# A change to a kernel

A Trainium2 kernel in raw Bass. Each change is traced through the code before it is run; then its result is given, and at the end why.

## The inputs

From the reference program:

~~~python
kernel_name = 'mk_lm_tower_d1_tok_ids512_r4_6ac916'
~~~

The reference program's inputs, by name, type and shape:

~~~text
x: int32 [8, 1024]
L0_tok_fine_embed_w: float32 [25000, 64]
L0_tok_coarse_embed_w: float32 [64, 64]
L0_tok_loc_to_cluster_w: float32 [64, 25000]
L0_tok_loc_to_cluster_b: float32 [64]
L0_attn_w_q: float32 [128, 128]
L0_attn_b_q: float32 [128]
L0_attn_w_k: float32 [128, 128]
L0_attn_b_k: float32 [128]
L0_attn_w_v: float32 [128, 128]
L0_attn_b_v: float32 [128]
L0_attn_g_q: float32 [128]
L0_attn_be_q: float32 [128]
L0_attn_g_k: float32 [128]
L0_attn_be_k: float32 [128]
L0_attn_w_o: float32 [128, 128]
L0_attn_b_o: float32 [128]
L0_ffn_router_w: float32 [64, 128]
L0_ffn_w1: float32 [512, 128]
L0_ffn_b1: float32 [512]
L0_ffn_w2: float32 [128, 512]
L0_ffn_b2: float32 [128]
~~~

## The kernel

This version passes the check below. Parts that the changes do not touch are left out, as marked.

~~~python
import concourse.bass as bass
from concourse import mybir
from contextlib import ExitStack
F32 = mybir.dt.float32
BF16 = mybir.dt.bfloat16
I32 = mybir.dt.int32
U32 = mybir.dt.uint32
ALU = mybir.AluOpType
ACT = mybir.ActivationFunctionType
AX = mybir.AxisListType
P = 128
BATCH, SEQ, DIM = 8, 1024, 128
HEADS = 8
HD = DIM // HEADS
HALF = DIM // 2
CLUSTERS = 64
EXPERTS = 64
# ... lines 18 to 21 left out
QSCALE = float(DIM) ** -0.5
WAYS = 4
SLOTS = 2
TILES = 4
CHUNK = TILES * P
ITERS = BATCH * SEQ // (CHUNK * WAYS)
PER_BATCH = SEQ // CHUNK
BANK = 512
HALVES = SEQ // BANK
TOKT = SEQ // P
PARTS = 3
# ... lines 33 to 42 stand in the diff
          w_o, b_o, router_t, w1_t, b1_c, w2_t, b2, out):
    qk_parts = nc.dram_tensor("qk_parts", (BATCH, 2, PARTS, P, SEQ), BF16).ap()
    v_rows = nc.dram_tensor("v_rows", (BATCH, P, TOKT, HEADS * VW), F32).ap()
    h_rows = nc.dram_tensor("h_rows", (ITERS, WAYS, P, TILES * DIM), F32).ap()
    o_cols = nc.dram_tensor("o_cols", (BATCH, GROUPS, P, SEQ), F32).ap()
    inv_l = nc.dram_tensor("inv_l", (BATCH * HEADS, SEQ), F32).ap()
    ctx = ExitStack()
# ... lines 50 to 55 stand in the diff
        c["ones"] = keep("ones", [P, P], BF16)
        c["expert_ids"] = keep("expert_ids", [P, EXPERTS])
        c["neg_half"] = keep("neg_half", [P, 2 * TILES])
        c["w_qkv"] = keep("w_qkv", [P, 3 * DIM])
        c["bias"] = keep("bias", [BIAS_ROWS, 5 * DIM])
        c["bias_parts"] = keep("bias_parts", [BIAS_ROWS, 5 * DIM], BF16)
        c["cluster_b"] = keep("cluster_b_sb", [P, CLUSTERS])
        c["coarse_w"] = keep("coarse_w_sb", [CLUSTERS, HALF])
        c["gain"] = keep("gain", [P, 2])
        c["shift"] = keep("shift", [P, 2])
        c["w_o"] = keep("w_o_sb", [P, DIM])
        c["router"] = keep("router_sb", [P, EXPERTS])
        c["w1"] = keep("w1_sb", [P, FFN])
        c["b1"] = keep("b1_sb", [P, FK])
        c["w2"] = keep("w2_sb", [P, FK, DIM])
        c["carry"] = keep("carry", [P, EXPERTS])
# ... lines 72 to 86 stand in the diff
    engine.wait_ge(sem, 1)
    engine.wait_ge(sem, n)
def add_bias(nc, c, dst, first, width):
    src = c["bias_parts"][:, first:first + width].unsqueeze(1).to_broadcast([BIAS_ROWS, BANK // width, width])
    nc.tensor.matmul(dst.rearrange("p (t n) -> p t n", n=width), c["ones"][0:BIAS_ROWS, :], src, start=True, stop=False)
def by_head(o_cols):
    return o_cols.rearrange("b g (h x) n -> (b g h) x n", x=HP)
def in_pieces(rows, piece):
    return rows.rearrange("r (s n) -> r s n", n=piece)
def preset(engine, sem, n):
    engine.sem_inc(sem, n)
def setup(nc, ctx, c, x_idx, cluster_b, coarse_w, w_q, b_q, w_k, b_k, w_v, b_v, g_q, be_q, g_k, be_k,
          w_o, b_o, router_t, w1_t, b1_c, w2_t, b2):
    made = ctx.enter_context(nc.semaphore("constants_made"))
    idx_int = ctx.enter_context(nc.sbuf_tensor("expert_ids_int", [P, EXPERTS], I32))
    idx_pad = ITERS * WAYS * TILES
    def rows(v, n=P):
        return v.rearrange("(a n) -> a n", a=1).to_broadcast([n, v.shape[0]])
    def column(v):
        return v.rearrange("(p a) -> p a", a=1)
    loads = [(c["w_qkv"][:, 0:DIM], w_q), (c["w_qkv"][:, DIM:2 * DIM], w_k), (c["w_qkv"][:, 2 * DIM:], w_v),
             (c["bias"][:, 0:DIM], rows(b_q, BIAS_ROWS)), (c["bias"][:, DIM:2 * DIM], rows(b_k, BIAS_ROWS)),
             (c["bias"][:, 2 * DIM:3 * DIM], rows(b_v, BIAS_ROWS)), (c["bias"][:, 3 * DIM:4 * DIM], rows(b_o, BIAS_ROWS)),
# ... lines 110 to 116 left out
    with nc.Block() as block:
        @block.sync
        def _(sp):
# ... lines 120 to 122 left out
        def _(pool):
# ... lines 124 to 131 left out
            nc.gpsimd.affine_select(out=c["ident"][:, :], in_=c["ident"][:, :], compare_op=ALU.not_equal, fill=1.0,
                                    base=0, pattern=[[-1, P]], channel_multiplier=1).then_inc(made, 1)
            nc.gpsimd.affine_select(out=c["later"][:, :], in_=c["later"][:, :], compare_op=ALU.is_ge, fill=1.0,
# ... lines 135 to 141 stand in the diff
            return [ctx.enter_context(nc.sbuf_tensor(f"{name}{w}", shape, dt)) for w in range(WAYS)]
        def sem(name):
            return ctx.enter_context(nc.semaphore("a_" + name))
        def way_sems(name):
            return [sem(f"{name}{w}") for w in range(WAYS)]
        idx = ways("idx", [P, TILES], I32)
        emb = ways("emb", [P, TILES, DIM])
        logit = ways("logit", [P, TILES, CLUSTERS])
        expo = ways("expo", [P, TILES, CLUSTERS])
        neg_max = ways("a_neg_max", [P, TILES])
        inv_sum = ways("a_inv_sum", [P, TILES])
        expo_t = ways("expo_t", [CLUSTERS, CHUNK])
        h = ways("h", [P, TILES, DIM])
# ... lines 155 to 163 stand in the diff
        mv2 = ways("a_mv2", [P, TILES * 2, 2])
# ... lines 165 to 171 stand in the diff
        psQK = [ctx.enter_context(nc.psum_tensor(f"a_psQK{i}", [P, 2, BANK], F32)) for i in range(SLOTS)] * (WAYS // SLOTS)
        ones_set = sem("ones_set")
        gain_scaled = sem("gain_scaled")
        bias_split = sem("bias_split")
        bias_ready = sem("bias_ready")
        bias_rest = ctx.enter_context(nc.sbuf_tensor("bias_rest", [BIAS_ROWS, 5 * DIM], F32))
        bias_part = [ctx.enter_context(nc.sbuf_tensor(f"bias_part{n}", [BIAS_ROWS, 5 * DIM], BF16)) for n in range(PARTS)]
        idx_copied = sem("idx_copied")
        gathered = way_sems("gathered")
# ... lines 181 to 186 left out
        exp_t_done = sem("exp_t_done")
        exp_t_copied = sem("exp_t_copied")
# ... lines 189 to 195 stand in the diff
        rstd_done = sem("rstd_done")
        xn_done = sem("xn_done")
# ... lines 198 to 200 left out
        silu_t_copied = sem("silu_t_copied")
        qk_projected = sem("qk_projected")
# ... lines 203 to 209 stand in the diff
        rstd2_done = sem("rstd2_done")
        k_offset_done = sem("k_offset_done")
# ... lines 212 to 215 left out
        part0_done = sem("part0_done")
        rest1_done = sem("rest1_done")
# ... lines 218 to 224 stand in the diff
                for w in range(WAYS):
# ... lines 226 to 231 stand in the diff
                    last = nc.vector.memset(vrow[w][:, :, :, HD:VW], 1.0)
                last.then_inc(ones_set, 1)
        with nc.Block() as block:
            @block.gpsimd
            def _(pool):
                def gather(r, ways_now):
                    for w in ways_now:
# ... lines 239 to 241 left out
                        for t in range(TILES):
                            nc.gpsimd.indirect_dma_start(
                                out=emb[w][:, t, :], out_offset=None, in_=table,
# ... lines 245 to 260 left out
                def subtract_part0(r, ways_now=range(WAYS)):
                    for w in ways_now:
# ... lines 263 to 269 stand in the diff
                regather(1, range(WAYS - 1))
                root_front(0)
                regather(1, range(WAYS - 1, WAYS))
                with pool.Fori(0, ITERS - 1) as it:
# ... lines 274 to 283 left out
            def _(dve):
                def logits(r):
                    for w in range(WAYS):
                        dve.wait_ge(gathered[w], (r + 1) * 16 * TILES)
                        nc.vector.tensor_tensor(logit[w][:, :, :], emb[w][:, :, HALF:DIM],
# ... lines 289 to 306 left out
                def coarse_half(r, ways_now=range(WAYS)):
                    for w in ways_now:
# ... lines 309 to 311 left out
                        dve.wait_ge(h_stored[w], (r + 1) * 16)
# ... lines 313 to 339 left out
                def silu(r):
                    for w in range(WAYS):
                        dve.wait_ge(tanh_done, r * WAYS + w + 1)
                        nc.vector.scalar_tensor_tensor(out=sx[w][:, :, :], in0=sx[w][:, :, :], scalar=1.0,
                                                       in1=xn[w][:, :, :], op0=ALU.add, op1=ALU.mult).then_inc(silu_done, 1)
                def stats_back(r, ways_now=range(WAYS)):
                    for w in ways_now:
                        dve.wait_ge(qk_copied, r * WAYS + w + 1)
                        for t in range(TILES):
                            for a in range(2):
                                last = nc.vector.bn_stats(stat2[w][:, 2 * t + a, :], qk[w][:, t, a, :])
# ... lines 351 to 360 left out
                def norm_back(r, ways_now=range(WAYS)):
                    for w in ways_now:
# ... lines 363 to 367 left out
                        for t in range(TILES):
                            last = nc.vector.tensor_scalar(qk[w][:, t, 0, :], qk[w][:, t, 0, :], mv2[w][:, 2 * t, 0:1],
                                                           rs3[w][:, 2 * t:2 * t + 1], ALU.subtract, ALU.mult)
                        last.then_inc(q_normed, 1)
# ... lines 372 to 378 stand in the diff
                nc.vector.tensor_scalar(c["gain"][:, 0:1], c["gain"][:, 0:1], QSCALE, None, ALU.mult).then_inc(gain_scaled, 1)
                nc.vector.tensor_scalar(c["shift"][:, 0:1], c["shift"][:, 0:1], QSCALE, None, ALU.mult).then_inc(gain_scaled, 1)
# ... lines 381 to 383 left out
                nc.vector.tensor_tensor(bias_rest[:, :], c["bias"][:, :], bias_part[0][:, :], ALU.subtract).then_inc(bias_split, 1)
# ... lines 385 to 387 left out
                nc.vector.tensor_tensor(bias_part[2][:, :], bias_rest[:, :], bias_part[1][:, :], ALU.subtract).then_inc(bias_split, 1)
                dve.wait_ge(bias_split, 5)
                for n in range(PARTS):
                    row = slice(n * HP, n * HP + 1)
# ... lines 392 to 399 left out
                with dve.Fori(0, ITERS - 1) as it:
# ... lines 401 to 419 left out
                    if w:
                        norm_back(ITERS - 1, (w - 1,))
# ... lines 422 to 432 stand in the diff
            def _(act):
                def copy_fine(r):
                    for w in range(WAYS):
                        act.wait_ge(gathered[w], (r + 1) * 16 * TILES)
                        act.wait_ge(h_stored[w], (r + 1) * 16)
                        nc.scalar.activation(h[w][:, :, 0:HALF], emb[w][:, :, 0:HALF], ACT.Copy).then_inc(fine_copied, 1)
# ... lines 439 to 442 left out
                def copy_exp_t(r):
                    for w in range(WAYS):
                        act.wait_ge(exp_t_done, r * WAYS + w + 1)
                        nc.scalar.activation(expo_t[w][:, :], psA[w][0:CLUSTERS, :], ACT.Copy).then_inc(exp_t_copied, 1)
                def tanh(r, ways_now=range(WAYS)):
                    for w in ways_now:
                        act.wait_ge(xn_done, r * WAYS + w + 1)
                        nc.scalar.activation(sx[w][:, :, :], xn[w][:, :, :], ACT.Tanh, scale=0.5).then_inc(tanh_done, 1)
                def copy_silu_t(r, ways_now):
                    for w in ways_now:
                        act.wait_ge(silu_t_done, r * WAYS + w + 1)
                        nc.scalar.activation(sx_t[w][:, :], psA[w][:, :], ACT.Copy, scale=0.5).then_inc(silu_t_copied, 1)
                def copy_projected(r, ways_now):
# ... lines 456 to 461 stand in the diff
                        act.wait_ge(v_projected, n)
                        nc.scalar.activation(vrow[w][:, :, :, 0:HD],
                                             psV[w][:, :].rearrange("p (t h d) -> p t h d", t=TILES, h=HEADS),
                                             ACT.Copy).then_inc(v_copied, 1)
                def norm_k(r, ways_now=range(WAYS)):
                    for w in ways_now:
                        act.wait_ge(k_offset_done, r * WAYS + w + 1)
                        for t in range(TILES):
                            last = nc.scalar.activation(qk[w][:, t, 1, :], qk[w][:, t, 1, :], ACT.Identity,
                                                        bias=k_offset[w][:, t:t + 1], scale=rs3[w][:, 2 * t + 1:2 * t + 2])
                        last.then_inc(k_normed, 1)
                def scale_qk(r, ways_now=range(WAYS)):
                    for w in ways_now:
                        act.wait_ge(qk_t_done, r * WAYS + w + 1)
                        for a in range(2):
                            last = nc.scalar.activation(full[w][:, a, :], psQK[w][:, a, :], ACT.Identity,
                                                        bias=c["shift"][:, a:a + 1], scale=c["gain"][:, a:a + 1])
                        last.then_inc(qk_scaled, 1)
                        act.wait_ge(parts_stored[w], (r + 1) * 16 * PARTS)
                        act.wait_ge(qk_scaled, r * WAYS + w + 1 + SLOTS)
                        nc.scalar.activation(part[0][w][:, :, :], full[w][:, :, :], ACT.Copy).then_inc(part0_done, 1)
# ... lines 483 to 489 stand in the diff
                tanh(0)
                copy_silu_t(0, range(SLOTS))
                act.wait_ge(gain_scaled, 2)
                with act.Fori(0, ITERS - 1) as it:
# ... lines 494 to 515 left out
            def _(pe):
# ... lines 517 to 577 left out
                pe.wait_ge(c["weights_loaded"], 16 * len(loads))
                transpose_exp(0, alone=True)
                coarse(0, alone=True)
                pe.wait_ge(bias_ready, PARTS)
                with pe.Fori(0, ITERS - 1) as it:
# ... lines 583 to 592 left out
            def _(sp):
                def store_h(r):
                    for w in range(WAYS):
                        sp.wait_ge(coarse_scaled, r * WAYS + w + 1)
                        sp.wait_ge(fine_copied, r * WAYS + w + 1)
                        sp.dma_start(h_rows[r, w], h[w][:, :, :].rearrange("p t n -> p (t n)")).then_inc(h_stored[w], 16)
                def store_v(r):
                    for w in range(WAYS):
                        sp.wait_ge(v_copied, r * WAYS + w + 1)
                        at = w % PER_BATCH
                        sp.dma_start(v_rows[r * (WAYS // PER_BATCH) + w // PER_BATCH, :, at * TILES:(at + 1) * TILES, :],
# ... lines 604 to 610 stand in the diff
                                                  at * CHUNK:(at + 1) * CHUNK].rearrange("a p n -> p a n"),
                                         part[n][w][:, :, :]).then_inc(parts_stored[w], 16)
# ... lines 613 to 652 stand in the diff
            return ctx.enter_context(nc.sbuf_tensor(name, shape, dt))
        def ps(name, shape):
# ... lines 655 to 676 stand in the diff
        prob_free = sem("prob_free")
        max_scored = sem("max_scored")
        max_free = sem("max_free")
        split = sem("split")
        max_t_done = sem("max_t_done")
# ... lines 682 to 688 stand in the diff
        with nc.Block() as block:
            @block.sync
            def _(sp):
# ... lines 692 to 697 stand in the diff
            @block.vector
            def _(dve):
# ... lines 700 to 719 stand in the diff
                            dst = dst.rearrange("o h (t a r) -> o a (h t) r", a=P // HP, r=HP)[:, a, :, :]
                            row = a * HP + n * MAXES % HP
                            sp.dma_start(dst, mpart_t[e % 2][row:row + MAXES, n * MAXES // HP, :]).then_inc(max_loaded[e % 2], 16)
                def store(p, half):
# ... lines 724 to 752 stand in the diff
                pair(PAIRS - 1, True)
                for i in range(2):
                    sp.wait_ge(o_stored[i], 16 + 16 * BATCH * GROUPS)
                sp.wait_ge(inv_stored, 16)
            @block.tensor
# ... lines 758 to 776 stand in the diff
                    if step % TOKT == 0 and heads[0] == 0:
                        e = step // TOKT
                        if e % (SETS // 2) == 0:
                            pe.wait_ge(cleared[buf], 1)
                        pe.wait_ge(max_loaded[e % 2], (p * (SETS // 2) + e // 2 + 1) * 16 * PLACES)
                    for hh in heads:
                        unit = step * GH + hh
                        pe.wait_ge(score_free, p * PAIR * GH + 1 + max(unit - SRING + 1, 0))
                        nc.tensor.matmul(psS[unit % SRING][:, :],
                                         ks[buf][0:ROWS, GH * gb + hh, tile * P:(tile + 1) * P],
                                         qs[buf][0:ROWS, half, GH * gb + hh, :],
# ... lines 788 to 793 stand in the diff
                    for hh in range(GH):
                        last_mm = nc.tensor.matmul(psO[HP * hh:HP * hh + VW, :], vs[buf][:, tile, GH * gb + hh, :],
                                                   prob[step % PRING][:, hh, :], start=tile == 0, stop=tile == TOKT - 1)
                    last_mm.then_inc(prob_free, 1)
                def pair(p, last):
                    for step in range(PAIR):
                        ahead = step + LEAD
                        units = find_max(p, ahead) if not (last and ahead >= PAIR) else iter(())
# ... lines 802 to 807 left out
                    add_values(p, PAIR - 1)
                pe.wait_ge(out_cleared, 1)
                for step in range(LEAD):
                    for _ in find_max(0, step):
                        pass
                with pe.Fori(0, PAIRS - 1) as p:
                    pair(p, False)
# ... lines 815 to 820 stand in the diff
                        for hh in range(GH):
                            unit = step * GH + hh
# ... lines 823 to 832 stand in the diff
                        unit = step % TOKT * M_STEP + m
                        count = step * M_STEP + m
# ... lines 835 to 870 stand in the diff
def load_outputs(sp, r, w, o_cols, inv_l, inputs):
    heads = bass.ds((r * (WAYS // PER_BATCH) + w // PER_BATCH) * HEADS, HEADS)
    tokens = slice(w % PER_BATCH * CHUNK, (w % PER_BATCH + 1) * CHUNK)
    sp.dma_start(inputs["o_in"][w][:, :], by_head(o_cols)[heads, 0:HD, tokens]).then_inc(inputs["o_loaded"][w], 16)
    sp.dma_start(inputs["inv_in"][w][:, :], inv_l[heads, tokens].unsqueeze(1).to_broadcast([HEADS, HD, CHUNK])).then_inc(
        inputs["o_loaded"][w], 16)
def load_h(sp, r, w, h_rows, inputs):
    sp.dma_start(inputs["h_in"][w][:, :], h_rows[r, w]).then_inc(inputs["h_loaded"][w], 16)
def finish(nc, c, h_rows, o_cols, inv_l, inputs, out):
    ctx = ExitStack()
    with ctx:
        def ways(name, shape, dt=F32):
            return [ctx.enter_context(nc.sbuf_tensor(f"{name}{w}", shape, dt)) for w in range(WAYS)]
        def sem(name):
            return ctx.enter_context(nc.semaphore("c_" + name))
        def way_sems(name):
            return [sem(f"{name}{w}") for w in range(WAYS)]
        late_rows = 2 * HEADS
        piece = late_rows * SEQ // P
        sums = ctx.enter_context(nc.sbuf_tensor("late_sums", [P, piece], F32))
        o_in, inv_in, h_in = inputs["o_in"], inputs["inv_in"], inputs["h_in"]
        half_o = ways("half_o", [P, CHUNK])
# ... lines 893 to 901 left out
        neg_max = ways("c_neg_max", [P, TILES])
# ... lines 903 to 909 left out
        second = ways("second", [P, TILES, EXPERTS])
        chosen = ways("chosen", [P, TILES, EXPERTS], BF16)
        before = ways("before", [P, TILES, EXPERTS])
# ... lines 913 to 957 left out
        res_stored = way_sems("res_stored")
        RES_PRESET = 2 * WAYS
        with nc.Block() as block:
            @block.sync
            def _(sp):
# ... lines 963 to 982 left out
        with nc.Block() as block:
            @block.sync
            def _(sp):
                sp.dma_start(sums[:, :], in_pieces(by_head(o_cols)[BATCH * HEADS - late_rows:, HD, :], piece)).then_inc(sums_loaded, 16)
                sp.wait_ge(sums_inverted, 1)
                sp.dma_start(in_pieces(inv_l[BATCH * HEADS - late_rows:, :], piece), sums[:, :]).then_inc(inv_stored, 16)
# ... lines 989 to 996 left out
            def _(pool):
# ... lines 998 to 1012 left out
            def _(act):
# ... lines 1014 to 1017 left out
                def copy_y_t(r):
                    for w in range(WAYS):
                        act.wait_ge(y_t_done, r * WAYS + w + 1)
                        nc.scalar.activation(y_t[w][:, :], psT[w][:, 0, :], ACT.Copy).then_inc(y_t_copied, 1)
# ... lines 1022 to 1031 left out
                def store(r):
                    for w in range(WAYS):
                        act.wait_ge(res_done, r * WAYS + w + 1 + RES_PRESET)
                        at = w % PER_BATCH
# ... lines 1036 to 1051 left out
            def _(pe):
# ... lines 1053 to 1103 left out
                def count(r, ways_now):
# ... lines 1105 to 1124 left out
            def _(dve):
# ... lines 1126 to 1135 left out
                def residual(r):
                    for w in range(WAYS):
# ... lines 1138 to 1141 left out
                        nc.vector.tensor_tensor(h2[w][:, :, :], psF[w][:, :].rearrange("p (t n) -> p t n", t=TILES),
                                                h_in[w][:, :].rearrange("p (t n) -> p t n", t=TILES), ALU.add).then_inc(h2_done, 1)
# ... lines 1144 to 1164 left out
                def softmax(r):
                    for w in range(WAYS):
# ... lines 1167 to 1169 left out
                        nc.vector.tensor_reduce(neg_max[w][:, :], scores, AX.X, ALU.max, negate=True).then_inc(max_found, 1)
# ... lines 1171 to 1271 left out
def kernel(**inputs):
# ... lines 1273 to 1276 left out
    t, at, f = "L0_tok_", "L0_attn_", "L0_ffn_"
# ... lines 1278 to 1296 left out
~~~

## The check

Each version is built for the chip and then run in the instruction-level simulator with its race detector on. The run must end, and the outputs must be finite and agree with the reference within bounds. A version can fail by a data race, a semaphore race, a deadlock, NaN or inf, wrong values, a read of memory that it has not written, or a refusal by the build. The simulator fills memory that was never written with NaN and refuses most reads of bytes that still belong to an earlier tile.

## Change 1, to the kernel above

~~~diff
--- before.py
+++ after.py
@@ -33,10 +33,15 @@
 Q_TERMS = (0, 0, 1, 1, 0, 2)
 K_TERMS = (0, 1, 0, 1, 2, 0)
 DATA_ROWS = HD * len(Q_TERMS)
+PEAK_TERMS = 4
+PEAK_ROWS = HD * PEAK_TERMS
 ROWS = DATA_ROWS + PARTS
 VW = HD + 1
 GH = 4
 GROUPS = HEADS // GH
+MAXES = GH * SEQ // P // HALVES
+GROUP_LOADS = (HALVES + 1) * len(Q_TERMS) + 2 * PEAK_TERMS
+LOAD_TURNS = ((0, 1, 4), (2, 3, 5))
 HP = 32
 BIAS_ROWS = (PARTS - 1) * HP + 1
 def build(nc, x_idx, table, cluster_b, coarse_w, w_q, b_q, w_k, b_k, w_v, b_v, g_q, be_q, g_k, be_k,
@@ -50,6 +55,9 @@
     with ctx:
         def keep(name, shape, dt=F32):
             return ctx.enter_context(nc.sbuf_tensor(name, shape, dt))
+        until_finish = ExitStack()
+        def keep_stack(name, shape, dt=F32):
+            return until_finish.enter_context(nc.sbuf_tensor(name, shape, dt))
         c = {name: ctx.enter_context(nc.semaphore(name)) for name in ("idx_loaded", "weights_loaded")}
         c["ident"] = keep("ident", [P, P])
         c["later"] = keep("later", [P, P], BF16)
@@ -72,15 +80,26 @@
         c["idx_all"] = keep("idx_all", [P, (ITERS + 1) * WAYS * TILES], I32)
         loads = setup(nc, ctx, c, x_idx, cluster_b, coarse_w, w_q, b_q, w_k, b_k, w_v, b_v, g_q, be_q, g_k, be_k,
                       w_o, b_o, router_t, w1_t, b1_c, w2_t, b2)
-        stacks = {name: ctx.enter_context(nc.semaphore("b_" + name + "0")) for name in ("loaded", "cleared")}
-        stacks["qs"] = keep("qs0", [ROWS, HALVES, HEADS, BANK], BF16)
-        stacks["ks"] = keep("ks0", [ROWS, HEADS, SEQ], BF16)
-        stacks["vs"] = keep("vs0", [P, TOKT, HEADS, VW])
-        embed(nc, c, loads, table, qk_parts, v_rows, h_rows, stacks)
         inputs = {name: [keep(f"{name}{w}", [P, CHUNK]) for w in range(WAYS)] for name in ("o_in", "inv_in", "h_in")}
         for name in ("o_loaded", "h_loaded"):
             inputs[name] = [ctx.enter_context(nc.semaphore(f"c_{name}{w}")) for w in range(WAYS)]
-        attend(nc, qk_parts, v_rows, o_cols, inv_l, h_rows, stacks, inputs)
+        maxima = {"neg_max": [keep(f"b_neg_max{i}", [P, MAXES]) for i in range(2)],
+                  "mrest": [keep(f"mrest{i}", [P, MAXES]) for i in range(2)],
+                  "mpart": [keep(f"mpart{i}", [P, PARTS + 1, MAXES], BF16) for i in range(2)],
+                  "mpart_t": [keep(f"mpart_t{i}", [P, (PARTS + 1) * MAXES // HP, HP], BF16) for i in range(2)]}
+        stacks = {"loaded": [[ctx.enter_context(nc.semaphore(f"b_loaded{i}_{g}")) for g in range(GROUPS)] for i in range(2)],
+                  "v_loaded": [ctx.enter_context(nc.semaphore(f"b_v_loaded{i}")) for i in range(2)],
+                  "cleared": ctx.enter_context(nc.semaphore("b_cleared0"))}
+        stacks["qs"] = keep_stack("qs0", [ROWS, HALVES, HEADS, BANK], BF16)
+        stacks["ks"] = keep_stack("ks0", [ROWS, HEADS, SEQ], BF16)
+        stacks["qd"] = keep_stack("qd0", [P, HEADS, SEQ], BF16)
+        stacks["kd"] = keep_stack("kd0", [P, HEADS, BANK], BF16)
+        stacks["vs"] = keep_stack("vs0", [P, TOKT, HEADS, VW])
+        stores = {name: [ctx.enter_context(nc.semaphore(f"a_{name}{w}")) for w in range(WAYS)]
+                  for name in ("h_stored", "v_stored", "parts_stored")}
+        embed(nc, c, loads, table, qk_parts, v_rows, h_rows, stacks, stores, inputs)
+        attend(nc, qk_parts, v_rows, o_cols, inv_l, h_rows, stacks, maxima, stores, inputs)
+        until_finish.close()
         finish(nc, c, h_rows, o_cols, inv_l, inputs, out)
 def wait_apart(engine, sem, n):
     engine.to_reg(n)
@@ -135,7 +154,7 @@
                                     base=0, pattern=[[-1, P]], channel_multiplier=1).then_inc(made, 1)
             nc.gpsimd.tensor_copy(c["expert_ids"][:, :], idx_int[:, :]).then_inc(made, 1)
     return loads
-def embed(nc, c, loads, table, qk_parts, v_rows, h_rows, stacks):
+def embed(nc, c, loads, table, qk_parts, v_rows, h_rows, stacks, stores, inputs):
     ctx = ExitStack()
     with ctx:
         def ways(name, shape, dt=F32):
@@ -155,9 +174,9 @@
         stat = ways("a_stat", [P, TILES, 6])
         mv = ways("a_mv", [P, TILES, 2])
         rs = ways("a_rs", [P, TILES])
-        xn = ways("xn", [P, TILES, DIM])
-        sx = ways("sx", [P, TILES, DIM])
-        sx_t = ways("sx_t", [P, CHUNK])
+        xn = [i[:, :].rearrange("p (t n) -> p t n", t=TILES) for i in inputs["o_in"]]
+        sx = [i[:, :].rearrange("p (t n) -> p t n", t=TILES) for i in inputs["inv_in"]]
+        sx_t = inputs["h_in"]
         qk = ways("qk", [P, TILES, 2, DIM])
         vrow = ways("vrow", [P, TILES, HEADS, VW])
         stat2 = ways("a_stat2", [P, TILES * 2, 6])
@@ -165,7 +184,7 @@
         rs3 = ways("a_rs3", [P, TILES * 2])
         k_offset = ways("k_offset", [P, TILES])
         full = ways("qk_full", [P, 2, CHUNK])
-        rest = ways("qk_rest", [P, 2, CHUNK])
+        rest = [q[:, :, :, :].rearrange("p t a n -> p (t a n)").rearrange("p (a n) -> p a n", a=2) for q in qk]
         part = [ways(f"qk_part{n}_", [P, 2, CHUNK], BF16) for n in range(PARTS)]
         psA = [ctx.enter_context(nc.psum_tensor(f"a_psA{i}", [P, BANK], F32)) for i in range(SLOTS)] * (WAYS // SLOTS)
         psV = [ctx.enter_context(nc.psum_tensor(f"a_psV{i}", [P, BANK], F32)) for i in range(SLOTS)] * (WAYS // SLOTS)
@@ -189,7 +208,7 @@
         coarse_done = sem("coarse_done")
         coarse_scaled = sem("coarse_scaled")
         fine_copied = sem("fine_copied")
-        h_stored = way_sems("h_stored")
+        h_stored, v_stored, parts_stored = stores["h_stored"], stores["v_stored"], stores["parts_stored"]
         stats_done = sem("stats_done")
         aggr_done = sem("aggr_done")
         both_var_done = sem("both_var_done")
@@ -203,7 +222,6 @@
         v_projected = sem("v_projected")
         qk_copied = sem("qk_copied")
         v_copied = sem("v_copied")
-        v_stored = way_sems("v_stored")
         stats2_done = sem("stats2_done")
         aggr2_done = sem("aggr2_done")
         means2_done = sem("means2_done")
@@ -218,7 +236,6 @@
         rest_by_dve = sem("rest_by_dve")
         part1_done = sem("part1_done")
         part2_done = sem("part2_done")
-        parts_stored = way_sems("parts_stored")
         with nc.Block() as block:
             @block.sync
             def _(sp):
@@ -226,6 +243,7 @@
                     for s in (h_stored, v_stored, parts_stored):
                         preset(sp, s[w], 16 * (PARTS if s is parts_stored else 1))
                 preset(sp, qk_scaled, SLOTS)
+                preset(sp, part2_done, WAYS)
             @block.vector
             def _(dve):
                 for w in range(WAYS):
@@ -263,7 +281,7 @@
                         n = r * WAYS + w + 1
                         pool.wait_ge(qk_scaled, n + SLOTS)
                         pool.wait_ge(part0_done, n)
-                        nc.gpsimd.tensor_tensor(rest[w][:, :, :], full[w][:, :, :], part[0][w][:, :, :],
+                        nc.gpsimd.tensor_tensor(rest[w], full[w][:, :, :], part[0][w][:, :, :],
                                                 ALU.subtract).then_inc(rest1_done, 1)
                 pool.wait_ge(c["idx_loaded"], 16)
                 gather(0, range(WAYS))
@@ -372,7 +390,7 @@
                 def subtract_part1(r, ways_now=range(WAYS), skipped=0):
                     for w in ways_now:
                         dve.wait_ge(part1_done, r * WAYS + w + 1 - skipped)
-                        nc.vector.tensor_tensor(part[2][w][:, :, :], rest[w][:, :, :], part[1][w][:, :, :],
+                        nc.vector.tensor_tensor(part[2][w][:, :, :], rest[w], part[1][w][:, :, :],
                                                 ALU.subtract).then_inc(part2_done, 1)
                 nc.vector.memset(stacks["ks"][DATA_ROWS:ROWS, :, :], 1.0).then_inc(stacks["cleared"], 1)
                 dve.wait_ge(c["weights_loaded"], 16 * len(loads))
@@ -422,11 +440,11 @@
                 norm_back(ITERS - 1, (WAYS - 1,))
                 for w in range(SLOTS):
                     dve.wait_ge(part0_done, (ITERS - 1) * WAYS + w + 1)
-                    nc.vector.tensor_tensor(rest[w][:, :, :], full[w][:, :, :], part[0][w][:, :, :], ALU.subtract).then_inc(rest_by_dve, 1)
+                    nc.vector.tensor_tensor(rest[w], full[w][:, :, :], part[0][w][:, :, :], ALU.subtract).then_inc(rest_by_dve, 1)
                     dve.wait_ge(rest_by_dve, 2 * w + 1)
-                    nc.vector.tensor_copy(part[1][w][:, :, :], rest[w][:, :, :]).then_inc(rest_by_dve, 1)
+                    nc.vector.tensor_copy(part[1][w][:, :, :], rest[w]).then_inc(rest_by_dve, 1)
                     dve.wait_ge(rest_by_dve, 2 * w + 2)
-                    nc.vector.tensor_tensor(part[2][w][:, :, :], rest[w][:, :, :], part[1][w][:, :, :],
+                    nc.vector.tensor_tensor(part[2][w][:, :, :], rest[w], part[1][w][:, :, :],
                                             ALU.subtract).then_inc(part2_done, 1)
                 subtract_part1(ITERS - 1, range(SLOTS, WAYS), skipped=SLOTS)
             @block.scalar
@@ -456,6 +474,7 @@
                     for w in ways_now:
                         n = r * WAYS + w + 1
                         act.wait_ge(qk_projected, n)
+                        act.wait_ge(part2_done, n)
                         nc.scalar.activation(qk[w][:, :, :, :].rearrange("p t a n -> p (t a n)"),
                                              psQK[w][:, :, :].rearrange("p b n -> p (b n)"), ACT.Copy).then_inc(qk_copied, 1)
                         act.wait_ge(v_stored[w], (r + 1) * 16)
@@ -483,7 +502,7 @@
                 def round_rest(r, ways_now=range(WAYS), skipped=0):
                     for w in ways_now:
                         act.wait_ge(rest1_done, r * WAYS + w + 1 - skipped)
-                        nc.scalar.activation(part[1][w][:, :, :], rest[w][:, :, :], ACT.Copy).then_inc(part1_done, 1)
+                        nc.scalar.activation(part[1][w][:, :, :], rest[w], ACT.Copy).then_inc(part1_done, 1)
                 copy_fine(0)
                 exponentials(0)
                 copy_exp_t(0)
@@ -604,7 +623,7 @@
                                      vrow[w][:, :, :, :].rearrange("p t h d -> p t (h d)")).then_inc(v_stored[w], 16)
                 def store_parts(r):
                     for w in range(WAYS):
-                        sp.wait_ge(part2_done, r * WAYS + w + 1)
+                        sp.wait_ge(part2_done, r * WAYS + w + 1 + WAYS)
                         for n in range(PARTS):
                             at = w % PER_BATCH
                             sp.dma_start(qk_parts[r * (WAYS // PER_BATCH) + w // PER_BATCH, :, n, :,
@@ -613,40 +632,49 @@
                 for dst, src in loads:
                     sp.dma_start(dst, src).then_inc(c["weights_loaded"], 16)
                 store_h(0)
-                with sp.Fori(0, ITERS - 1) as it:
+                store_v(0)
+                store_h(1)
+                store_parts(0)
+                for w in range(PER_BATCH):
+                    sp.wait_ge(parts_stored[w], 2 * 16 * PARTS)
+                    sp.wait_ge(v_stored[w], 2 * 16)
+                for turn in LOAD_TURNS:
+                    load_terms(sp, 0, 0, turn, qk_parts, stacks, stacks["loaded"][0][0])
+                with sp.Fori(1, ITERS - 1) as it:
                     store_v(it)
                     store_h(it + 1)
                     store_parts(it)
-                for w in range(PER_BATCH):
-                    sp.wait_ge(parts_stored[w], ITERS * 16 * PARTS)
-                    sp.wait_ge(v_stored[w], ITERS * 16)
-                load_stacks(sp, 0, qk_parts, v_rows, stacks["qs"], stacks["ks"], stacks["vs"], stacks["loaded"])
+                for turn in LOAD_TURNS:
+                    load_terms(sp, 0, 1, turn, qk_parts, stacks, stacks["loaded"][0][1])
+                load_values(sp, 0, v_rows, stacks["vs"], stacks["v_loaded"][0])
                 store_v(ITERS - 1)
                 store_parts(ITERS - 1)
-                for w in range(WAYS):
-                    sp.wait_ge(h_stored[w], (ITERS + 1) * 16)
-                    sp.wait_ge(v_stored[w], (ITERS + 1) * 16)
-                    sp.wait_ge(parts_stored[w], (ITERS + 1) * 16 * PARTS)
-def load_stacks(sp, batch, qk_parts, v_rows, qs, ks, vs, loaded):
-    for i, (qp, kp) in enumerate(zip(Q_TERMS, K_TERMS)):
+def load_terms(sp, batch, g, terms, qk_parts, into, loaded):
+    heads = slice(g * GH, (g + 1) * GH)
+    def part(a, n):
+        return qk_parts[batch, a, n].rearrange("(h d) n -> d h n", d=HD)[:, heads, :]
+    for i in terms:
         r = slice(i * HD, (i + 1) * HD)
         for half in range(HALVES):
-            sp.dma_start(qs[r, half, :, :], qk_parts[batch, 0, qp].rearrange("(h d) (s n) -> d s h n", d=HD, s=HALVES)[:, half]).then_inc(
-                loaded, 16)
-        sp.dma_start(ks[r, :, :], qk_parts[batch, 1, kp].rearrange("(h d) n -> d h n", d=HD)).then_inc(loaded, 16)
-    sp.dma_start(vs[:, :, :, :].rearrange("p t h d -> p t (h d)"), v_rows[batch]).then_inc(loaded, 16)
-def attend(nc, qk_parts, v_rows, o_cols, inv_l, h_rows, stacks, inputs):
+            sp.dma_start(into["qs"][r, half, heads, :], part(0, Q_TERMS[i])[:, :, half * BANK:(half + 1) * BANK]).then_inc(loaded, 16)
+        sp.dma_start(into["ks"][r, heads, :], part(1, K_TERMS[i])).then_inc(loaded, 16)
+        if i < PEAK_TERMS:
+            r = slice(PEAK_ROWS + i * HD, PEAK_ROWS + (i + 1) * HD)
+            sp.dma_start(into["qd"][r, heads, :], part(0, Q_TERMS[i])).then_inc(loaded, 16)
+            sp.dma_start(into["kd"][r, heads, :], part(1, K_TERMS[i])[:, :, BANK:]).then_inc(loaded, 16)
+def load_values(sp, batch, v_rows, vs, v_loaded):
+    sp.dma_start(vs[:, :, :, :].rearrange("p t h d -> p t (h d)"), v_rows[batch]).then_inc(v_loaded, 16)
+def attend(nc, qk_parts, v_rows, o_cols, inv_l, h_rows, stacks, maxima, stores, inputs):
     STEPS = HALVES * TOKT
     PAIR = 2 * GROUPS * STEPS
     PAIRS = BATCH // 2
     LEAD = TOKT + 5
     SRING, MRING, PRING = 3, 2, 4
     HTILES = TOKT // HALVES
-    MAXES = GH * HTILES
     M_STEP = MAXES // TOKT
     SETS = 2 * GROUPS * HALVES
     PLACES = PARTS * (P // HP)
-    LOADS = (HALVES + 1) * len(Q_TERMS) + 1
+    SPLITS = 4
     ctx = ExitStack()
     with ctx:
         def sb(name, shape, dt=F32):
@@ -655,22 +683,22 @@
             return ctx.enter_context(nc.psum_tensor(name, shape, F32))
         def sem(name):
             return ctx.enter_context(nc.semaphore("b_" + name))
-        qs = [stacks["qs"], sb("qs1", [ROWS, HALVES, HEADS, BANK], BF16)]
-        ks = [stacks["ks"], sb("ks1", [ROWS, HEADS, SEQ], BF16)]
+        second = {"qs": sb("qs1", [ROWS, HALVES, HEADS, BANK], BF16), "ks": sb("ks1", [ROWS, HEADS, SEQ], BF16),
+                  "qd": sb("qd1", [P, HEADS, SEQ], BF16), "kd": sb("kd1", [P, HEADS, BANK], BF16)}
+        into = [stacks, second]
+        qs, ks, qd, kd = ([i[name] for i in into] for name in ("qs", "ks", "qd", "kd"))
         vs = [stacks["vs"], sb("vs1", [P, TOKT, HEADS, VW])]
         prob = [sb(f"prob{i}", [P, GH, BANK]) for i in range(PRING)]
-        neg_max = [sb(f"b_neg_max{i}", [P, MAXES]) for i in range(2)]
-        mrest = [sb(f"mrest{i}", [P, MAXES]) for i in range(2)]
-        mpart = [sb(f"mpart{i}", [P, PARTS + 1, MAXES], BF16) for i in range(2)]
-        mpart_t = [sb(f"mpart_t{i}", [P, (PARTS + 1) * MAXES // HP, HP], BF16) for i in range(2)]
+        neg_max, mrest, mpart, mpart_t = (maxima[name] for name in ("neg_max", "mrest", "mpart", "mpart_t"))
         ot = [sb(f"ot{i}", [P, BANK]) for i in range(2)]
         early_rows = (BATCH - 2) * HEADS
         sums = sb("early_sums", [early_rows * HALVES, BANK])
         psS = [ps(f"psS{i}", [P, BANK]) for i in range(SRING)]
         psM = [ps(f"psM{i}", [P, HALVES, BANK]) for i in range(MRING)]
         psO = ps("psO", [P, BANK])
-        loaded = [stacks["loaded"], sem("loaded1")]
+        loaded, v_loaded = stacks["loaded"], stacks["v_loaded"]
         cleared = [stacks["cleared"], sem("cleared1")]
+        stores_landed = sem("stores_landed")
         out_cleared = sem("out_cleared")
         scored = sem("scored")
         score_free = sem("score_free")
@@ -682,7 +710,6 @@
         max_loaded = [sem(f"max_loaded{i}") for i in range(2)]
         out_free = sem("out_free")
         o_stored = [sem(f"o_stored{i}") for i in range(2)]
-        SPLITS = 4
         sums_loaded = sem("sums_loaded")
         sums_inverted = sem("sums_inverted")
         inv_stored = sem("inv_stored")
@@ -692,6 +719,7 @@
                 preset(sp, score_free, 1)
                 preset(sp, prob_free, PRING)
                 preset(sp, max_free, MRING)
+                preset(sp, max_t_done, 2)
                 preset(sp, out_free, 1)
                 for i in range(2):
                     preset(sp, o_stored[i], 16)
@@ -700,20 +728,32 @@
                 nc.vector.memset(psO[:, :], 0.0).then_inc(out_cleared, 1)
                 for i in range(2):
                     nc.vector.memset(mpart[i][:, PARTS, :], 0.0)
-        def load(sp, batch, buf):
-            load_stacks(sp, batch, qk_parts, v_rows, qs[buf], ks[buf], vs[buf], loaded[buf])
         def place(step):
             g = step // STEPS
             return g, (g // GROUPS) % 2, g % GROUPS, step % STEPS // TOKT, step % TOKT
         with nc.Block() as block:
             @block.gpsimd
             def _(pool):
+                def split_maxima(n, i):
+                    k = n * SPLITS
+                    pool.wait_ge(max_free, (n + 1) * MAXES + MRING)
+                    pool.wait_ge(max_t_done, n + 1)
+                    nc.gpsimd.tensor_copy(mpart[i][:, 0, :], neg_max[i][:, :]).then_inc(split, 1)
+                    pool.wait_ge(split, k + 1)
+                    nc.gpsimd.tensor_tensor(mrest[i][:, :], neg_max[i][:, :], mpart[i][:, 0, :], ALU.subtract).then_inc(split, 1)
+                    pool.wait_ge(split, k + 2)
+                    nc.gpsimd.tensor_copy(mpart[i][:, 1, :], mrest[i][:, :]).then_inc(split, 1)
+                    pool.wait_ge(split, k + 3)
+                    nc.gpsimd.tensor_tensor(mpart[i][:, 2, :], mrest[i][:, :], mpart[i][:, 1, :], ALU.subtract).then_inc(split, 1)
+                pool.wait_ge(stores_landed, 1)
                 nc.gpsimd.memset(ks[1][DATA_ROWS:ROWS, :, :], 1.0).then_inc(cleared[1], 1)
+                for n in range(BATCH * SETS // 2):
+                    split_maxima(n, n % 2)
             @block.sync
             def _(sp):
                 def place_maxima(p, e):
                     buf, gb, half = e // (GROUPS * HALVES) % 2, e // HALVES % GROUPS, e % HALVES
-                    sp.wait_ge(max_t_done, p * SETS + e + 1)
+                    sp.wait_ge(max_t_done, p * SETS + e + 3)
                     for a in range(P // HP):
                         for n in range(PARTS):
                             dst = qs[buf][DATA_ROWS + n:DATA_ROWS + n + 1, half, GH * gb:GH * (gb + 1), :]
@@ -724,29 +764,48 @@
                     sp.wait_ge(out_free, p * (PAIR // TOKT) + half + 2)
                     sp.dma_start(o_cols[2 * p + half // 4, half // 2 % 2, :, half % 2 * BANK:(half % 2 + 1) * BANK],
                                  ot[half % 2][:, :]).then_inc(o_stored[half % 2], 16)
-                def load_next(p, buf, last):
-                    if buf == 1 or not last:
-                        sp.wait_ge(prob_free, p * PAIR + (PAIR // 2 if buf == 0 else 0) + PRING)
-                        load(sp, 2 * p + 2 - buf, buf)
-                    if buf == 1 and last:
+                def load_next(p, e, last):
+                    if e in (0, 1):
+                        if e == 0:
+                            sp.wait_ge(prob_free, p * PAIR + PRING)
+                        load_terms(sp, 2 * p + 1, 1, LOAD_TURNS[e], qk_parts, second, loaded[1][1])
+                        if e == 1:
+                            load_values(sp, 2 * p + 1, v_rows, vs[1], v_loaded[1])
+                    elif not last:
+                        g, buf = (0, 0) if e < 4 else (1, 0) if e < 6 else (0, 1)
+                        if e % 2 == 0:
+                            sp.wait_ge(prob_free, p * PAIR + e * TOKT + PRING)
+                        load_terms(sp, 2 * p + 2 + buf, g, LOAD_TURNS[e % 2], qk_parts, into[buf], loaded[buf][g])
+                        if e == 5:
+                            load_values(sp, 2 * p + 2, v_rows, vs[0], v_loaded[0])
+                def sums_of_early(e):
+                    if e == 2:
                         for i in range(2):
                             sp.wait_ge(o_stored[i], 16 + 16 * (BATCH - 2) * GROUPS)
                         sp.dma_start(sums[:, :], in_pieces(by_head(o_cols)[0:early_rows, HD, :], BANK)).then_inc(sums_loaded, 16)
-                    if buf == 0 and last:
+                    if e == 4:
                         sp.wait_ge(sums_inverted, 1)
                         sp.dma_start(in_pieces(inv_l[0:early_rows, :], BANK), sums[:, :]).then_inc(inv_stored, 16)
                 def pair(p, last):
                     for e in range(SETS):
                         if not (last and e == SETS - 1):
                             place_maxima(p, e + 1)
-                        if e % (SETS // 2) == 0:
-                            load_next(p, 0 if e else 1, last)
+                        load_next(p, e, last)
+                        if last:
+                            sums_of_early(e)
                         if last and e == SETS - 2:
                             sp.wait_ge(inv_stored, 16)
                             for w in range(WAYS):
                                 load_outputs(sp, 0, w, o_cols, inv_l, inputs)
                                 load_h(sp, 0, w, h_rows, inputs)
                         store(p, e)
+                for w in range(WAYS):
+                    sp.wait_ge(stores["h_stored"][w], (ITERS + 1) * 16)
+                    sp.wait_ge(stores["v_stored"][w], (ITERS + 1) * 16)
+                    sp.wait_ge(stores["parts_stored"][w], (ITERS + 1) * 16 * PARTS)
+                preset(sp, stores_landed, 1)
+                for turn in LOAD_TURNS:
+                    load_terms(sp, 1, 0, turn, qk_parts, second, loaded[1][0])
                 place_maxima(0, 0)
                 with sp.Fori(0, PAIRS - 1) as p:
                     pair(p, False)
@@ -758,19 +817,18 @@
             def _(pe):
                 def find_max(p, step):
                     g, buf, gb, half, _ = place(step)
-                    if step % (GROUPS * STEPS) == 0:
-                        pe.wait_ge(loaded[buf], (p + 1 + step // PAIR) * 16 * LOADS)
+                    if step % STEPS == 0:
+                        pe.wait_ge(loaded[buf][gb], (p + 1 + step // PAIR) * 16 * GROUP_LOADS)
                     for m in range(M_STEP):
                         unit = step % TOKT * M_STEP + m
                         hh = GH * gb + unit // HTILES
+                        at = half * BANK + unit % HTILES * P
                         count = step * M_STEP + m
                         pe.wait_ge(max_free, p * PAIR * M_STEP + count + 1)
-                        for kh in range(HALVES):
-                            last_mm = nc.tensor.matmul(psM[count % MRING][:, kh, :],
-                                                       qs[buf][0:DATA_ROWS, half, hh, unit % HTILES * P:(unit % HTILES + 1) * P],
-                                                       ks[buf][0:DATA_ROWS, hh, kh * BANK:(kh + 1) * BANK],
-                                                       start=True, stop=True)
-                        last_mm.then_inc(max_scored, 1)
+                        nc.tensor.matmul(psM[count % MRING][:, 0, :], qs[buf][0:PEAK_ROWS, half, hh, unit % HTILES * P:(unit % HTILES + 1) * P],
+                                         ks[buf][0:PEAK_ROWS, hh, 0:BANK], start=True, stop=True)
+                        nc.tensor.matmul(psM[count % MRING][:, 1, :], qd[buf][PEAK_ROWS:P, hh, at:at + P],
+                                         kd[buf][PEAK_ROWS:P, hh, :], start=True, stop=True).then_inc(max_scored, 1)
                         yield
                 def score(p, step, heads):
                     g, buf, gb, half, tile = place(step)
@@ -788,6 +846,8 @@
                                          start=True, stop=True).then_inc(scored, 1)
                 def add_values(p, step):
                     g, buf, gb, _, tile = place(step)
+                    if step % (PAIR // 2) == 0:
+                        pe.wait_ge(v_loaded[buf], (p + 1) * 16)
                     pe.wait_ge(score_free, p * PAIR * GH + (step + 1) * GH + 1)
                     if tile == 0:
                         pe.wait_ge(out_free, p * (PAIR // TOKT) + step // TOKT + 1)
@@ -815,6 +875,10 @@
                 pair(PAIRS - 1, True)
             @block.scalar
             def _(act):
+                def copy_out(p, half):
+                    act.wait_ge(prob_free, p * PAIR + (half + 1) * TOKT + PRING)
+                    act.wait_ge(o_stored[half % 2], (p * (PAIR // TOKT // 2) + half // 2 + 1) * 16)
+                    nc.scalar.activation(ot[half % 2][:, :], psO[:, :], ACT.Copy).then_inc(out_free, 1)
                 def pair(p):
                     for step in range(PAIR):
                         act.wait_ge(prob_free, p * PAIR + step + 1)
@@ -823,10 +887,19 @@
                             act.wait_ge(scored, p * PAIR * GH + unit + 1)
                             nc.scalar.activation(prob[step % PRING][:, hh, :], psS[unit % SRING][:, :],
                                                  ACT.Exp).then_inc(score_free, 1)
+                        if step and step % TOKT == 0:
+                            copy_out(p, step // TOKT - 1)
+                    copy_out(p, PAIR // TOKT - 1)
+                act.wait_ge(stores_landed, 1)
                 with act.Fori(0, PAIRS) as p:
                     pair(p)
             @block.vector
             def _(dve):
+                def turn_maxima(p, e):
+                    i = e % 2
+                    dve.wait_ge(split, (p * SETS + e + 1) * SPLITS)
+                    nc.vector.transpose(mpart_t[i][:, :, :].rearrange("p b r -> p (b r)"),
+                                        mpart[i][:, :, :].rearrange("p n m -> p (n m)")).then_inc(max_t_done, 1)
                 def find_max(p, step):
                     e = step // TOKT
                     for m in range(M_STEP):
@@ -835,36 +908,20 @@
                         dve.wait_ge(max_scored, p * PAIR * M_STEP + count + 1)
                         nc.vector.tensor_reduce(neg_max[e % 2][:, unit:unit + 1], psM[count % MRING][:, :, :],
                                                 AX.XY, ALU.max, negate=True).then_inc(max_free, 1)
-                    if step % TOKT == TOKT - 1:
-                        i, k = e % 2, (p * SETS + e) * SPLITS
-                        dve.wait_ge(max_free, p * PAIR * M_STEP + (step + 1) * M_STEP + MRING)
-                        nc.vector.tensor_copy(mpart[i][:, 0, :], neg_max[i][:, :]).then_inc(split, 1)
-                        dve.wait_ge(split, k + 1)
-                        nc.vector.tensor_tensor(mrest[i][:, :], neg_max[i][:, :], mpart[i][:, 0, :], ALU.subtract).then_inc(split, 1)
-                        dve.wait_ge(split, k + 2)
-                        nc.vector.tensor_copy(mpart[i][:, 1, :], mrest[i][:, :]).then_inc(split, 1)
-                        dve.wait_ge(split, k + 3)
-                        nc.vector.tensor_tensor(mpart[i][:, 2, :], mrest[i][:, :], mpart[i][:, 1, :], ALU.subtract).then_inc(split, 1)
-                        dve.wait_ge(split, k + 4)
-                        nc.vector.transpose(mpart_t[i][:, :, :].rearrange("p b r -> p (b r)"),
-                                            mpart[i][:, :, :].rearrange("p n m -> p (n m)")).then_inc(max_t_done, 1)
-                def copy_out(p, half):
-                    dve.wait_ge(prob_free, p * PAIR + (half + 1) * TOKT + PRING)
-                    dve.wait_ge(o_stored[half % 2], (p * (PAIR // TOKT // 2) + half // 2 + 1) * 16)
-                    nc.vector.tensor_copy(ot[half % 2][:, :], psO[:, :]).then_inc(out_free, 1)
                 def pair(p, last):
                     for step in range(PAIR):
                         ahead = step + LEAD
                         if not (last and ahead >= PAIR):
                             find_max(p, ahead)
-                        if last and step == 2 * TOKT:
+                        if ahead % TOKT == 0 and not (last and ahead > PAIR):
+                            turn_maxima(p, ahead // TOKT - 1)
+                        if last and step == 3 * TOKT:
                             dve.wait_ge(sums_loaded, 16)
                             nc.vector.reciprocal(sums[:, :], sums[:, :]).then_inc(sums_inverted, 1)
-                        if step and step % TOKT == 0:
-                            copy_out(p, step // TOKT - 1)
-                    copy_out(p, PAIR // TOKT - 1)
                 for step in range(LEAD):
                     find_max(0, step)
+                    if step == TOKT:
+                        turn_maxima(0, 0)
                 with dve.Fori(0, PAIRS - 1) as p:
                     pair(p, False)
                 pair(PAIRS - 1, True)
~~~

### Trace

1. Hunks in order.
- Constants: `PEAK_ROWS`=64, `MAXES`=16, `GROUP_LOADS`=26, `LOAD_TURNS`.
- `until_finish` holds `qs0, ks0, qd0, kd0, vs0`. `inputs` and `maxima` are allocated first. `loaded[2][2]`, `v_loaded` and `stores` outlive `embed`.
- `xn, sx, sx_t` alias `o_in, inv_in, h_in`, and `rest` aliases `qk`.
- `part2_done` is preset to 4, ACT gains a wait on it, and `store_parts` waits 4 higher.
- SP in `embed`: trip 0 is peeled, batch 0 loads per group, and the final store waits are removed.
- `load_terms` and `load_values` replace `load_stacks`.
- `attend`: adds `qd1, kd1` and `stores_landed`, and presets `max_t_done` to 2. Splitting moves to Pool, `load_next` is rewritten, and `sums_of_early` is new.
- PE: two row-tile matmuls into `psM`, and new waits on `loaded` and `v_loaded`.
- `copy_out` moves to ACT. DVE keeps `find_max` and `turn_maxima`, and the reciprocal moves to step 24.

2. Numbers: ITERS=4, PER_BATCH=2, STEPS=16, PAIR=64, PAIRS=4, LEAD=13, SETS=8, M_STEP=2.

3. Space in `attend`, per partition. Two sets of 16+16+16+8 KiB give 112. `vs` adds 8.5, `prob` 32, `ot` 4, `sums` 2 and `inputs` 24, for 182.5 KiB. The printed constants add about 8 KiB; `FFN` is left out. That leaves roughly 17 KiB under 208. `embed` drops 40 KiB and gains 48. The stacks are the last SBUF tensors in `build`, so `until_finish.close()` frees from the top.

4. Can `rest` overwrite live `qk`? Pool waits `qk_scaled` at n+SLOTS, which follows ACT's wait on `qk_t_done`. The PE lines raising `qk_t_done` are left out. DVE's tail waits `part0_done`, later still. In the other direction, the copy into `qk[w]` waits `part2_done` ≥ 4r+w+1. With the preset of 4, r=0 passes, and r=1, w=0 needs 5, the first real subtraction. That subtraction waited `part1_done`, so both readers of `rest` are finished. `store_parts(0)`, w=0 also needs 5, which agrees. Whether the new wait can cycle depends on the ACT and DVE loop bodies, which are left out.

5. Aliases on `inputs`. `load_outputs` and `load_h` first write them in the last pair of `attend`, two blocks after `embed` last uses them.

6. Peeled SP trip. Batch 0 is r=0, w=0,1. The waits `parts_stored` 96 = 48+48 and `v_stored` 32 = 16+16 cover it, including the group-1 loads and `load_values` issued later. `Fori(1,3)` covers r=1,2, and the tail covers r=3.

7. Removed final waits. Stores still read `h`, `vrow` and `part` when their bytes pass to `attend`. Which engines write the new tensors?
- SP writes `second`, `vs1` and `sums` after its `stores` waits (80, 80, 240).
- Pool's memset of `ks[1]` follows `pool.wait_ge(stores_landed, 1)`.
- ACT writes `prob` and `ot` after `act.wait_ge(stores_landed, 1)`.
- DVE writes `psO`, the kept `maxima`, and `sums` only after `sums_loaded`.

Every increment still in flight lands on a semaphore that `build` owns.

8. Load counts. 6·3+4·2=26 DMAs, or 416 per group, and the two turns cover terms 0 to 5. PE waits `(p+1+ahead//64)*416`:
- ahead 16, `[0][1]`, p+1: filled in `embed`, then at e=4,5.
- ahead 32, `[1][0]`, p+1: filled before the loop, then at e=6,7 for batch 2p+3.
- ahead 48, `[1][1]`, p+1: filled at e=0,1.
- ahead 64, `[0][0]`, p+2: filled at e=2,3.

`v_loaded[0]` gets one load in `embed` and one per e=5, and `v_loaded[1]` gets one per e=1. Both match `(p+1)*16`.

9. Do reloads hit live data? e=2 waits `prob_free` 64p+16+4, so `add_values` of step 15 is done, the last step of buffer 0, group 0. e=4 covers step 31, which also frees `vs[0]` for e=5. e=6 covers step 47. e=0 covers the whole previous pair and `vs[1]`. Each refill therefore also follows PE's previous wait on that semaphore.

10. New matmuls. `qd` and `kd` rows 64 to 127 are written by four terms of 16 rows. Both operands start at partition 64 with K=64, N=512. The Trainium skill (PSUM) forbids two row tiles in one bank at once. Here tile 0 always writes `psM[..][:, 0, :]` and tile 64 always writes `[:, 1, :]`, each a 2 KiB bank, and PSUM totals 3+4+1=8 banks. The skill (TensorE) states that matmuls complete in order, so one `max_scored` increment covers both. The maximum omits terms (0,2) and (2,0), about 2^-16 relative. It is only a shift, and it cancels against the row sum.

11. Pool splits. There are 32 calls, and DVE turns number 1+3·8+7=32: ahead 16 to 72 gives e=1 to 8, and the last pair stops at ahead 64.
- `max_free` ≥ 16(n+1)+2 means all 16 reductions of set n are done.
- `max_t_done` ≥ n+1 with preset 2 means turn n−2 is done, which frees `mpart[i]` and `mrest[i]`.
- `neg_max[i]` is rewritten from step 8(n+2). `turn_maxima(n)` at step 8(n+1) has already waited `split` 4(n+1).
- All Pool operands are in SBUF, and a `split` wait stands between successive instructions.

12. `mpart_t[i]` against the DMAs of set e−2. Turn e follows `max_scored` for ahead 8(e+1), issued at PE step 8e−5. PE waited `max_loaded` for set e−2 at step 8e−16, so those DMAs have landed. `place_maxima` waits 8p+e+3, which is turn e plus the preset.

13. Cycles in `attend`? `place_maxima(e+1)` needs `find_max(8e+16)`. For ahead 48 (e=4) the loads came at e=0,1. For ahead 64 (e=6) they came at e=2,3. For half 0 to 6, `copy_out(half)` follows the exponentials of step 8(half+1), which need set half+1, placed before `store(half)`. `add_values` at tile 0 waits on that copy, and its own exponentials precede it on ACT. The PE interleave is left out. ACT reads `psO` after `prob_free` and PE rewrites it after `out_free`.

14. `sums_of_early(2)` waits `o_stored` 208 while the 13th store is in flight. Can that store's partial counts meet the wait? `store(3,0)` waited on `copy_out(3,0)`, which itself waited `o_stored[0]` ≥ (12+0+1)·16=208. Half 1 is likewise gated on `o_stored[1]`, so 208 was reached before either store was issued. DVE's wait at step 24 needs SP at e=2, which needs turn 3 (step 19) and `store(1)`, both earlier. `inv_stored` is raised at e=4 and waited at e=6.

15. Weighing. No printed line yields a fault. The riskiest new access is `attend` reusing bytes that the unwaited stores still read, closed by the `stores` waits and `stores_landed`. Next is the overwrite of `qk` over `rest`, closed by `act.wait_ge(part2_done, n)`. What stays open rests on unseen lines: the loop order around that wait, `FFN`, and SP's larger number of loop-indexed DMAs. The version should pass.

Verdict before the run: it passes the check (chance of passing: 80 in 100).

### Result

The version failed with a data race.

~~~text
RaceCondition: Serialization hazard (Pool instruction with Q7 core 0 writing SBUF partitions 96-111 then Pool instruction with Q7 core 6 writing SBUF partitions 96-111): the earlier instruction is Pool instruction #162 and engine Pool is only synchronized with Pool instructions through #161 when the current instruction issues; two Q7 cores both reading, or both writing, the same 16 SBUF partitions at the same time can corrupt data and hang the Pool engine (seen on trn2 hardware). Make the Pool engine wait for the earlier instruction's completion before it issues the current one.
Earlier instruction:
I-2115 :  PL Memset wait:S[b_stores_landed]>=1 out=[dt.bfloat16@ks1_set+786432:[[8192, 3], [1, 8192]]] mode=Const constant=16256  update:S[b_cleared1]++1
Current instruction:
I-2118 :  PL TensorCopy wait:S[b_max_t_done]>=1 out=[dt.bfloat16@mpart0_set:[[64, 128], [1, 16]]] in=[dt.float32@b_neg_max0_set:[[16, 128], [1, 16]]]  update:S[b_split]++1
~~~

## Trying a fix

The message names two Pool writes with no wait between them: instruction #162, the Memset of `ks[1][DATA_ROWS:ROWS, :, :]`, and the first TensorCopy of `split_maxima(0, 0)`. `DATA_ROWS` is 16·6 = 96 and `ROWS` is 99, so the memset starts at partition 96, and Q7 core 0, counted from that start, serves 96-111. The copy into `mpart[0]` starts at partition 0, so core 6 serves 96-111. The copy waits on `max_free` and `max_t_done`, neither raised by the memset; Pool is synchronized only through #161. Moving the splitting to Pool behind this memset set the fault off. A repair can make Pool wait for `cleared[1]`, once, before the split loop. Later printed splits all start at partition 0, so their cores keep the same partitions.

~~~diff
--- before.py
+++ after.py
@@ -748,4 +748,5 @@
                 pool.wait_ge(stores_landed, 1)
                 nc.gpsimd.memset(ks[1][DATA_ROWS:ROWS, :, :], 1.0).then_inc(cleared[1], 1)
+                pool.wait_ge(cleared[1], 1)
                 for n in range(BATCH * SETS // 2):
                     split_maxima(n, n % 2)
~~~

The memset is the only instruction that raises `cleared[1]`, so the new wait orders its completion before every split. It adds no cycle: the memset needs only `stores_landed`, which SP raises before it waits on any maxima. PE keeps its own wait for the same count, and no increment is added. Space is unchanged. The remaining risk is a second fault that this early stop hid, in the moved splits, the row-tile matmuls or the refills of the stacks. Chance of passing: 85 in 100.

The patched version passed the check.

The run confirms that waiting for `cleared[1]` before the first split removes the race and that no second fault stood behind it under this check; the patched version was not run on a chip. The patch cures the fault. It gives up only the overlap of the memset with the first copy and keeps the whole change. No other printed Pool pair in `attend` needs the same wait.

## Why change 1 failed

The deciding rule comes from the message: two Q7 cores must not both write, or both read, the same 16 partitions at once, whichever tensors they access. In the kernel before the change, the memset was the only Pool instruction of that block.

The Trainium skill (GPSIMD Engine Reference) states that consecutive Pool instructions are no barrier between cores. On a chip, whether the two cores meet depends on timing.

The trace in hindsight. Step 11 went wrong: "All Pool operands are in SBUF, and a `split` wait stands between successive instructions." That fails at the first copy of `split_maxima(0, 0)`: no `split` wait, direct or through another engine, stands between it and the memset. Step 7 checked what precedes the memset ("follows `pool.wait_ge(stores_landed, 1)`") and not what follows it. The only printed wait on `cleared[1]` was PE's.

Between calls no Pool line waits on `split` for the last subtraction of call n, yet the first copy of call n+1 follows it. That copy waits through `max_free` for all reductions of set n+1, and DVE issues the later ones only after `turn_maxima(n)` has waited `split` 4(n+1).

Step 15's "No printed line yields a fault." is false for the memset and the first copy, and the verdict with it.

To carry over. When a change appends Pool instructions behind an existing one, compare the partitions that each Q7 core serves, counted from the operand's start, in every pair that no wait orders, across helper-call boundaries too. Where two different cores would both read or both write the same 16 partitions, look for a wait that orders the later instruction after the earlier one's completion, directly or through another engine, even if the tensors are unrelated.
